# A change to a kernel

A Trainium2 kernel in raw Bass. Each change is traced through the code before it is run; then its result is given, and at the end why.

## The inputs

The reference program's inputs, by name, type and shape:

~~~text
x: float32 [16, 128, 128]
ctx_1024: float32 [16, 77, 128]
L0_attn_Wq: float32 [128, 128]
L0_attn_bq: float32 [128]
L0_attn_Wk: float32 [128, 128]
L0_attn_bk: float32 [128]
L0_attn_Wv: float32 [128, 128]
L0_attn_bv: float32 [128]
L0_attn_Wo: float32 [128, 128]
L0_attn_bo: float32 [128]
L0_attn_rel_table: float32 [129, 8]
L0_xattn_Wq: float32 [128, 1024]
L0_xattn_Wk: float32 [128, 1024]
L0_xattn_Wv: float32 [128, 1024]
L0_xattn_Wo: float32 [1024, 128]
L0_ffn_router_w: float32 [8, 128]
L0_ffn_router_b: float32 [8]
L0_ffn_experts_inter: float32 [7, 128, 512]
L0_ffn_experts_out: float32 [7, 512, 128]
L1_attn_q_w: float32 [128, 128]
L1_attn_k_w: float32 [128, 128]
L1_attn_v_w: float32 [128, 128]
L1_attn_Wq: float32 [16, 16, 8]
L1_attn_Wk: float32 [16, 16, 8]
L1_attn_g_w: float32 [256, 128]
L1_attn_g_b: float32 [256]
L1_attn_base_decay_logits: float32 [16, 16]
L1_attn_out_w: float32 [128, 128]
L1_attn_out_b: float32 [128]
L1_attn_ln_g: float32 [128]
L1_attn_ln_b: float32 [128]
L1_xattn_in_proj_weight: float32 [384, 128]
L1_xattn_in_proj_bias: float32 [384]
L1_xattn_out_proj_weight: float32 [128, 128]
L1_xattn_out_proj_bias: float32 [128]
L1_ffn_w1: float32 [512, 128]
L1_ffn_conv_w: float32 [512, 1, 3]
L1_ffn_conv_b: float32 [512]
L1_ffn_w2: float32 [128, 512]
~~~

## The kernel

This version passes the check below. Parts that the changes do not touch are left out, as marked.

~~~python
from contextlib import ExitStack
import numpy as np
import concourse.bass as bass
from concourse import mybir
F32 = mybir.dt.float32
BF16 = mybir.dt.bfloat16
U32 = mybir.dt.uint32
ALU = mybir.AluOpType
ACT = mybir.ActivationFunctionType
AX = mybir.AxisListType
P = 128
B = 16
C = 77
H = 16
# ... lines 15 to 18 left out
M = 2 * P - 1
RROW = H * M
E = 7
HID = 512
HC = HID // P
CAP = B * P // (E + 1)
SLOTS = E * CAP
R = 16
# ... lines 27 to 32 stand in the diff
PART_A = {"a0_wq": P, "a0_wk": P, "a0_wv": P, "a0_rel": 4 * P, "a0_rel_last": H,
          "a0_bv": P, "a0_bq": 1, "a0_bk": 1, "head8": 4}
PART_K = {"c0_wk": H * XH}
PART_B = {"c0_wv": H * XH, "a0_wo": P, "c0_wq": H * XH, "c0_wo": XC * P, "m_router": E + 1}
PART_L = {"a1_wqs": P, "a1_wk": P, "a1_wks": P, "a1_wv": P, "a1_wg": H * R, "a1_rq": 2 * P, "a1_rk": 2 * P,
          "a1_wo": P, "c1_wq": P, "c1_wk": P, "c1_wv": P, "c1_wo": P, "a1_wq": P}
PART_F = {"f_w1": HID, "f_w2": HC * P}
COLUMNS = {"c1_bq": 1, "c1_bk": 1, "a1_gb": 2, "a1_decay": 2}
# ... lines 41 to 59 left out
ORDER1 = {
    "pe": ("a_t2:1 a_t3:1 b_t1:-1 b_t2:-1 b_t3:-1 a_s:2 keys:2 b_q a_v:1 b_s0 b_s1 a_qkv:4 b_v0:-1 b_v1:-1 "
            "a_out:1 b_out:-1 rel_last:4 b_r:-2 v0 b_lg:-2 rel:4 b_x:1 a_t0:2 a_t1:2 r_rank:-3 b_t0").split(),
    "dve": ("a_t3 b_t1:-2 b_t3:-2 a_m0:1 b_qhi:-1 a_m1:1 b_m0:-1 b_m1:-1 b_l0:-1 b_m2:-1 b_l1:-1 b_l2:-1 a_div "
            "b_norm:-3 b_u0:-2 b_m3:-1 b_u1:-2 a_qkv:3 b_l3:-1 b_sum0:-1 a_add b_rec0:-1 a_st rel_last:3 "
            "b_add:-2 a_ag b_sum1:-1 a_ln r_p1:-4 r_n:-5 b_lg:-3 r_w:-19 r_a:-3 r_b:-4 b_st:-2 r_s:-3 r_p0:-3 "
            "b_rec1:-1 b_ag:-2 v0:-1 a_t1:1 r_rows:-4 r_c:-4").split(),
    "act": ("a_e0:4 b_qlo:2 a_e1:4 a_e2:4 a_v:3 a_qkv:6 b_e0:2 keys:4 b_e1:2 a_e3:4 b_e2:2 b_e3:2 b_r a_ln:3 "
            "v0:2 r_a rel0:6 rel1:6 b_x:3 rel2:6 rel3:6 a_t0:4 b_ln:1 b_t0:2 a_t2:4 b_t2:2").split(),
    "pool": "b_n0:1 b_n1:1 r_send:-9 rel_fill:5".split(),
    "sp": "load_rel:5 store_rel:6".split(),
}
UNTIL1 = 14
TAIL1 = {
    "pe": ("a_t0:12 a_t2:12 rel:14 b_x:13 v0:13 b_s0:12 b_t1:10 a_out:13 b_t2:9 r_rank:13 b_s1:13 r_rank:8 "
# ... lines 75 to 85 left out
            "a_v:11 a_v:12 b_x:10 a_t3:12 b_t0:12 keys:15").split(),
    "dve": ("r_rows:13 b_m3:10 r_w:9 b_t3:9 b_m2:12 b_l2:10 b_m0:12 a_st:11 b_add:11 b_u1:10 b_t3:10 b_u0:9 "
# ... lines 88 to 109 left out
            "a_t1:12 b_u0:11 r_rows:8 b_u1:11 b_ag:10 a_t3:12 r_w:6 b_norm:8").split(),
    "act": ("b_e0:12 b_t2:9 b_t2:10 b_e3:14 b_e3:10 b_t0:14 a_e3:12 b_qlo:10 a_t2:15 a_e0:12 a_qkv:15 a_t2:12 "
# ... lines 112 to 116 left out
            "b_x:15 a_ln:12 b_x:12 b_qlo:13 b_e1:13 a_ln:14 a_v:11 a_e3:13 b_e2:14 b_ln:14 a_e0:15 b_e3:12 "
            "v0:10 v0:15 b_qlo:12 r_a:15 b_ln:8 b_e1:12 b_t2:15 b_x:14 a_v:15 a_e2:15 keys:14 b_t2:13 b_e2:12 "
            "keys:15 a_e1:14 r_a:11 r_a:9 b_e1:10 a_e1:12 b_t2:12 b_ln:12 b_r:9 b_e0:14 a_ln:15 keys:12 a_v:12 "
            "b_t2:11 b_t0:12 b_t0:13 a_e2:12 b_t0:11 a_e2:13 b_e0:11 rel2:15 b_e0:13 b_t0:10 b_e2:11 a_ln:11 "
            "b_r:8").split(),
    "pool": ("rel_fill:14 r_send:5 b_n1:11 r_send:6 r_send:3 b_n0:15 b_n0:13 b_n1:15 r_send:7 r_send:4 r_send:8 "
            "rel_fill:15 b_n0:12 r_send:9 r_send:1 r_send:10 r_send:11 b_n1:13 r_send:12 b_n1:14 r_send:13 "
            "b_n0:14 b_n1:12 r_send:14 b_n0:11 r_send:15 r_send:0 r_send:2").split(),
# ... lines 125 to 138 stand in the diff
BEGUN1 = dict.fromkeys(("a_qkv", "rel", "rel0", "rel1", "rel2", "rel3", "rel_last", "rel_fill"), 2)
BEGUN2 = {**dict.fromkeys(("c_s0", "c_s1", "c_st", "c_ag", "c_ln", "c_norm", "d_x", "d_qk", "d_gv", "d_gates", "d_gate",
                           "d_sig", "d_fade", "d_r0", "d_r1", "d_rope", "d_rank"), 1), "gather": 2}
def rounds(order, until=B + 24, tail=()):
    left = {}
    for i in range(-8, until):
        for entry in order:
            name, _, shift = entry.partition(":")
# ... lines 147 to 154 left out
def decoder(nc, x_in, xT_in, cT_in, w_a, w_k, w_b, w_l, w_f, w_up, w_down, columns, rows, conv, consts, out,
            rel_dram, xg_dram, yg_dram):
    with ExitStack() as ctx:
        def sb(name, shape, dt=F32):
            return ctx.enter_context(nc.sbuf_tensor(name, shape, dt))
        def sem(name):
            return ctx.enter_context(nc.semaphore(name))
        bank = [ctx.enter_context(nc.psum_tensor(f"bank{i}", [P, 512], F32)) for i in range(8)]
# ... lines 163 to 246 left out
        w1e = rext[:, :, :].rearrange("p h m -> p (h m)")[:, 0:E * HID]
# ... lines 248 to 255 left out
        wconv = flat0[:, at:at + 3 * HID].rearrange("p (i n) -> p i n", i=3)
        at += 3 * HID
        scd = flat0[:, at:at + H * P].rearrange("p (h i) -> p h i", h=H)
# ... lines 259 to 263 left out
        qd = kbd[0][:, :, :].rearrange("p (c a) t -> p c a t", c=2)
        kd = kbd[1][:, 0:2, :]
# ... lines 266 to 269 left out
        hqT = oTb[:, 0:2, :].rearrange("p h i -> p (h i)").bitcast(BF16)
        xd = oTb[:, 2, :]
        y2, xb, xb2, xe = (oTb[:, i, :] for i in (3, 4, 5, 6))
        xTd, xTe, oTd, rbe, oTe, qe = oTa[:], xTb[:], xTr[:], rba[:], q[0][:], q[1][:]
        g = [[pTa[:, 3 * k + i, :] for i in range(3)] for k in range(2)]
        pTe = pTb
        dqm = rb[:, 0:4, :].rearrange("p (c a) t -> p c a t", c=2)
        dk, dq = rb[:, 4:6, :], rb[:, 6:8, :]
# ... lines 278 to 285 stand in the diff
        def strip(i):
            return slice(32 * i, 32 * i + 32)
        def half(i):
            return slice(64 * i, 64 * i + 64)
        def heads(v):
            return v.rearrange("p q (a c) -> p q a c", c=40)[:, :, :, 0:DH]
        def by_head(ap):
            return ap.rearrange("p (q a d) -> p q a d", q=4, a=4)
# ... lines 294 to 300 left out
        pre_pool, pre_act, pre_ones = sem("pre_pool"), sem("pre_act"), sem("pre_ones")
# ... lines 302 to 313 left out
        var, inv = ({k: sem(f"{k}_{n}") for k in "abcdDef"} for n in ("var", "inv"))
# ... lines 315 to 324 left out
        w_sum, w_mean, w_ready = (sem(n) for n in ("w_sum", "w_mean", "w_ready"))
        xb_ready = {k: sem(f"xb_{k}") for k in "de"}
        d_qk, d_gv, d_gate0, d_gate1, d_gate, d_faded, d_v, d_rope, d_rank, d_qkd, d_att, d_masked = (sem(n) for n in (
            "d_qk", "d_gv", "d_gate0", "d_gate1", "d_gate", "d_faded", "d_v", "d_rope", "d_rank", "d_qkd", "d_att",
            "d_masked"))
        f_xd, f_xT_ps, f_xT, f_h, f_e, f_e1, f_sig, f_hq, f_hT, f_hT_sb = (sem(n) for n in (
            "f_xd", "f_xT_ps", "f_xT", "f_h", "f_e", "f_e1", "f_sig", "f_hq", "f_hT", "f_hT_sb"))
        def need(eng, s, value):
            if value > 0:
                eng.wait_ge(s, value)
# ... lines 335 to 341 left out
        def _(sp):
# ... lines 343 to 374 left out
            sp.dma_start(cbias, conv[3:4].partition_broadcast(32)).then_inc(ld_conv, 16)
# ... lines 376 to 391 left out
        @block.gpsimd
        def _(pool):
            G = nc.gpsimd
            G.memset(ones[:], 1.0).then_inc(pre_ones, 1)
            G.memset(eps[:], EPS).then_inc(pre_ones, 1)
            for t in va:
                G.memset(t[:], 0.0).then_inc(pre_pool, 1)
            G.memset(nmb[:], 0.0).then_inc(pre_pool, 1)
# ... lines 400 to 407 stand in the diff
                pool.wait_ge(r_mid, 4 * t + 4)
                shape = [P, H, MAX_REL - 1]
                G.tensor_tensor(rext[:, :, 0:MAX_REL - 1], rext[:, :, MAX_REL - 1:MAX_REL].broadcast_to(shape),
                                ones[:, 0:1].unsqueeze(2).broadcast_to(shape), ALU.mult).then_inc(r_left, 1)
                pool.wait_ge(r_lastc, t + 1)
                if t == 0:
                    return
                shape = [P, H, MAX_REL]
                G.tensor_tensor(rext[:, :, MAX_REL - 1 + P:M], rl[:].unsqueeze(2).broadcast_to(shape),
# ... lines 417 to 420 left out
            for t in range(0, B, 4):
                G.tensor_tensor(x_all[:, t:t + 4, :], x_all[:, t:t + 4, :],
                                row("a0_bo").unsqueeze(1).broadcast_to([P, 4, P]), ALU.add).then_inc(xb_ready["d"], 1)
            rel_fill(1)
            def b_even_(j):
                def f(t):
                    pool.wait_ge(recips["b"], 2 * t + 1 + j)
                    part = slice(8 * j, 8 * j + 8)
                    G.tensor_tensor(pB[:, part, :], pB[:, part, :], recb[:, part].unsqueeze(2).broadcast_to([P, 8, C]),
                                    ALU.mult).then_inc(b_even, 1)
                return f
            def send(t):
# ... lines 433 to 435 left out
                for k in range(2):
                    G.indirect_dma_start(
# ... lines 438 to 441 left out
            def gather(t):
# ... lines 443 to 448 left out
                need(pool, var["c"], t - 2)
                for k in range(2):
                    G.indirect_dma_start(
                        out=g[k][t % 3], out_offset=None, in_=yg_dram if t else yg_dram[0:(E + 1) * P], in_offset=bass.IndirectOffsetOnAxis(
                            ap=of_slot[:, 2 * t + k:2 * t + k + 1], axis=0)).then_inc(ld_g[t % 3], 16)
            def d_res(t):
# ... lines 455 to 459 left out
                G.tensor_tensor(xb, x_all[:, t, :], row("a1_bo"), ALU.add).then_inc(xb_ready["d"], 1)
                G.tensor_tensor(xb2, x_all[:, t, :], row("a1_lnb"), ALU.add).then_inc(xb_ready["d"], 1)
            def e_res(t):
                pool.wait_ge(normed["D"], t + 1)
                need(pool, var["e"], t)
                G.tensor_tensor(xe, xD[t % 2], row("c1_bo"), ALU.add).then_inc(xb_ready["e"], 1)
            def d_fade(t):
                pool.wait_ge(d_gate, t + 1)
                G.tensor_tensor(eg, eg, dk, ALU.mult).then_inc(d_faded, 1)
            pool.wait_ge(ld_conv, 32)
            pool.wait_ge(w_ready, 2)
            G.tensor_tensor(wconv, wconv, fw[:, 0:HID].unsqueeze(1).broadcast_to([P, 3, HID]), ALU.mult
                            ).then_inc(w_ready, 1)
# ... lines 473 to 478 left out
        def _(pe):
            def mm(out_, lhsT, rhs, start=True, stop=True):
                return pe.matmul(out_, lhsT, rhs, start=start, stop=stop)
            def idle(b, n):
                for _ in range(n):
                    mm(bank[b][:, 0:2 * P], ones[:], k_sb[:, 0:2 * P])
# ... lines 485 to 495 left out
            def rel_scores(t):
# ... lines 497 to 500 left out
                need(pe, var["a"], t - 2)
                for i in range(4):
                    mm(bank[i][:], q[t % 3][strip(i), :], w("a0_rel")[strip(i), :]).then_inc(r_s, 1)
# ... lines 504 to 514 left out
            def a_scores(t):
# ... lines 516 to 519 left out
                for i in range(4):
                    mm(bank[i][:], q[t % 3][strip(i), :], kbd[t % 3][strip(i), :, :]).then_inc(scores["a"], 1)
            def a_turn(i):
                def f(t):
                    pe.wait_ge(exped["a"], 4 * t + i + 1)
                    if t + 2 < B:
                        pe.wait_ge(r_mid, 4 * (t + 2) + i + 1)
                    need(pe, oT_ready["a"], t)
                    need(pe, var["a"], t)
                    for a in range(4):
                        last = pe.transpose(bank[i][:, a * P:(a + 1) * P], sc[:, 4 * i + a, :], ident)
                    last.then_inc(a_turned, 1)
                return f
            def head_products(ps, v, pT, nk):
                for a in range(4):
                    for s in range(4):
                        mm(ps[strip(s), 0:P], v[0:nk, s, 32 * a:32 * a + 32], pT[0:nk, 4 * s + a, :],
                           start=(a == 0), stop=(a == 3))
            def head_sums(ps, pT, nk):
                for a in range(4):
                    for s in range(4):
                        last = mm(ps[strip(s), P:2 * P], const("onesband", 32 * a, 32 * a + 32)[0:nk, :],
# ... lines 542 to 574 left out
                def f(t):
                    pe.wait_ge(b_qhi if j else b_qlo, t + 1)
                    if j == 0:
                        need(pe, b_pT_act, 2 * t - 1)
                        need(pe, b_pT_dve, 2 * t - 1)
                    for c in range(4 * j, 4 * j + 4):
                        for i in range(2):
                            last = mm(bank[(4 if j else 6) + i][:, (c % 4) * C:(c % 4 + 1) * C], q0[half(i), c, :],
                                      k0[half(i), t, c, :])
                            if c % 4 == 3:
                                last.then_inc(scores["b"], 1)
                return f
            def b_turn(i):
                def f(t):
                    pe.wait_ge(b_even, 2 * t + 1 + i // 2)
                    if i == 0:
                        pe.wait_ge(v_lo, t + 1)
                        if t + 1 < B:
                            pe.wait_ge(xT_ready["a"], t + 2)
                    if i == 1:
                        need(pe, var["b"], t)
                    if i == 2:
                        pe.wait_ge(v_hi, t + 1)
                    if i == 3:
                        need(pe, lg_sb, t - 1)
                        if t - 3 in BATCH_AT and t + 1 < B:
                            pe.wait_ge(r_slots, 2 * sum(1 for b in BATCHES if b[1] <= t - 2) - 1)
                    for a in range(4):
                        last = pe.transpose(bank[(6, 7, 4, 5)[i]][0:C, a * P:(a + 1) * P], pB[:, 4 * i + a, :], ident)
                    last.then_inc(turned, 1)
                return f
            def less_max(ps, ready):
                for a in range(4):
                    for i in range(4):
                        last = mm(ps[i][0:C, a * P:(a + 1) * P], picksel[strip(i), a, :], nmT[strip(i), :],
# ... lines 610 to 614 left out
            def b_values(j):
                def f(t):
                    if t == B - 2 and j == 0:
                        idle(3, 6)
                    pe.wait_ge(b_pT_act, 2 * t + 1 + j)
                    pe.wait_ge(b_pT_dve, 2 * t + 1 + j)
                    if t + 1 < B:
                        pe.wait_ge(maxed["b"], 4 * (t + 1) + 1 + 2 * j)
                    for u in range(2):
                        for v in range(2):
                            for s in range(4):
                                h = 4 * (2 * j + u) + s
                                last = mm(bank[4 if j else 6][strip(s), (2 * u + v) * P:(2 * u + v + 1) * P],
                                          v0[0:C, h, 32 * v:32 * v + 32], pTb[0:C, at_key(h), :])
                    last.then_inc(values["b"], 1)
# ... lines 630 to 645 left out
            def b_r(t):
                if t == B - 1:
                    idle(3, 5)
# ... lines 649 to 656 left out
            def b_lg(t):
                if t == B - 2:
                    idle(3, 3)
                pe.wait_ge(xT_ready["b"], t + 1)
                mm(bank[5][:, P:P + E + 1], xTr[:], w("m_router")).then_inc(logits, 1)
            def rank(t):
# ... lines 663 to 666 left out
                if t >= B - 2:
                    idle(3, 5)
# ... lines 669 to 684 left out
            a_qkv_(0)
            rel_last(0)
            rel_scores(0)
            keys(0, 12)
            a_qkv_(1)
            keys(12, 14)
            rel_last(1)
            rel_scores(1)
# ... lines 693 to 699 stand in the diff
                "b_x": b_x, "b_q": b_q_, "b_s0": b_scores(0), "b_s1": b_scores(1), **{f"b_t{i}": b_turn(i) for i in range(4)},
                "b_v0": b_values(0), "b_v1": b_values(1), "b_out": b_out,
                "v0": v0_, "b_r": b_r, "b_lg": b_lg, "r_rank": rank}, BEGUN1, UNTIL1, TAIL1["pe"])
            pe.wait_ge(ld_wl, 16)
            flat = cT[:, :, :].rearrange("p b j -> p (b j)")
            for i, (lo, hi) in enumerate(((0, 6), (6, 11), (11, 16))):
                mm(bank[i][:, 0:(hi - lo) * C], w("c1_wk"), flat[:, lo * C:hi * C]).then_inc(k0_ps, 1)
            idle(3, 15)
# ... lines 708 to 716 left out
            def m_up_(n):
# ... lines 718 to 721 left out
                for c in range(HC):
                    last = mm(bank[4 + n % 3][:, c * P:(c + 1) * P],
                              w1e[:, n % E * HID + c * P:n % E * HID + (c + 1) * P], xgT[:, n, :])
                last.then_inc(m_up, 1)
            def m_down_(n):
# ... lines 727 to 729 left out
                if n == 1:
                    pe.wait_ge(w_ready, 1)
                need(pe, m_y_dve if n % 2 else m_y_act, n // 2)
                for c in range(HC):
                    last = mm(bank[7 if n % 2 else 3][:, 0:P], hid[n % 4][:, c, :],
                              w2e[:, (n % E * HC + c) * P:(n % E * HC + c + 1) * P], start=(c == 0), stop=(c == HC - 1))
                last.then_inc(m_down, 1)
            def d_x(t):
                pe.wait_ge(normed["c"], t + 1)
                need(pe, var["d"], t)
# ... lines 740 to 746 stand in the diff
            def d_gv_(t):
                pe.wait_ge(xT_ready["c"], t + 1)
                need(pe, oT_ready["d"], t)
                mm(bank[2][:, 0:P], w("a1_wg", 0, P), xTd)
                mm(bank[2][:, P:2 * P], w("a1_wg", P, 2 * P), xTd)
                mm(bank[2][:, 2 * P:3 * P], xTd, w("a1_wv")).then_inc(d_gv, 1)
            def d_rank_(t):
                pe.wait_ge(d_rope, t + 1)
                for i, name in enumerate(("a1_rq", "a1_rk")):
                    for c in range(2):
# ... lines 757 to 779 stand in the diff
                pe.wait_ge(d_masked, 4 * t + 4)
                for a in range(4):
                    for s in range(4):
                        h = 4 * s + a
                        c, i, u = h // 8, h % 8 // 2, h % 2
                        last = mm(bank[2][strip(s), 0:P], vd[:, s, 32 * a:32 * a + 32], scd[:, 4 * i + 2 * c + u, :],
                                  start=(a == 0), stop=(a == 3))
                last.then_inc(values["d"], 1)
            def d_out(t):
                pe.wait_ge(oT_ready["d"], t + 1)
                mm(bank[0][:, 0:P], oTd, w("a1_wo")).then_inc(proj["d"], 1)
            def e_x(t):
# ... lines 792 to 794 left out
            def e_q_(t):
                if t == B - 1:
                    idle(1, 2)
                pe.wait_ge(xT_ready["D"], t + 1)
                mm(bank[3][:, P:2 * P], w("c1_wq"), xTe).then_inc(b_q, 1)
            def e_scores(t):
                pe.wait_ge(b_qlo, B + t + 1)
                need(pe, var["e"], t)
                pe.wait_ge(v_hi, B + t + 1)
                for i in range(4):
                    mm(bank[3 + i][:, 0:4 * C], qe[strip(i), :], k1bd[strip(i), :, t * C:(t + 1) * C]
                       ).then_inc(scores["b"], 1)
            def e_nm(t):
                pe.wait_ge(maxed["b"], 4 * (B + t) + 4)
                pe.transpose(bank[6][:, 3 * P:4 * P], nme[:], ident).then_inc(nm_ps, 1)
            def e_turn(t):
                pe.wait_ge(nm_sb, t + 1)
                for a in range(4):
                    for i in range(4):
                        mm(bank[3 + i][0:C, a * P:(a + 1) * P], k1bd[strip(i), a, t * C:(t + 1) * C], qe[strip(i), :],
                           start=(a == 0), stop=False)
            def e_inj(t):
                less_max(bank[3:7], turned)
            def e_values(t):
                if t == B - 1:
                    idle(1, 4)
# ... lines 821 to 823 left out
            def e_out(t):
                pe.wait_ge(oT_ready["e"], t + 1)
                mm(bank[4][:, 0:P], oTe, w("c1_wo")).then_inc(proj["e"], 1)
            def v1(t):
                pe.wait_ge(exped["b"], 4 * (B + t))
                mm(bank[5][0:C, 0:P], cT[:, t, :], w("c1_wv")).then_inc(v_ps, 1)
            def f_x(t):
                if t >= B - 2:
# ... lines 832 to 837 stand in the diff
                mm(bank[7][:], onesrow[:], cbrow[:], stop=False)
                for i in range(3):
                    last = mm(bank[7][:], xdT[:, i:i + P], wconv[:, i, :], start=False, stop=(i == 2))
                last.then_inc(f_h, 1)
            def f_turn(t):
                if t == B - 1:
                    idle(1, 9)
                pe.wait_ge(f_hq, t + 1)
# ... lines 846 to 848 left out
            def f_down(t):
# ... lines 850 to 856 left out
            for n in range(2 * E):
                if n + 2 < 2 * E:
                    m_up_(n + 2)
                m_down_(n)
                if n == 11:
                    d_x(0)
                if n == 12:
                    d_qk_(0)
                    d_gv_(0)
            d_rank_(0)
            pe.wait_ge(m_y_act, 7)
# ... lines 868 to 874 stand in the diff
        @block.scalar
        def _(act):
            A = nc.scalar
            A.dma_start(wk, w_k).then_inc(ld_keys, 16)
            A.dma_start(k_sb[:], consts).then_inc(ld_c, 16)
            A.dma_start(col_sb[:], columns).then_inc(ld_c, 16)
            A.dma_start(x_all[:], x_in).then_inc(ld_x, 16)
            A.dma_start(wb[:], w_b).then_inc(ld_wb, 16)
# ... lines 883 to 893 left out
                def f(t):
                    if i == 0:
                        need(act, st_rel, 16 * t)
                    act.wait_ge(r_s, 4 * t + i + 1)
                    A.activation(rext[:, 4 * i:4 * i + 4, MAX_REL - 1:MAX_REL - 1 + P],
                                 bank[i][:].rearrange("p (a r) -> p a r", a=4), ACT.Copy).then_inc(r_mid, 1)
# ... lines 900 to 911 left out
                def f(t):
                    act.wait_ge(maxed["a"], 4 * t + i + 1)
                    for h in range(4 * i, 4 * i + 4):
                        last = A.activation(sc[:, h, :], sc[:, h, :], ACT.Exp, bias=nmxa[:, h:h + 1], scale=-1.0)
                    last.then_inc(exped["a"], 1)
                return f
            def a_turn(i):
                def f(t):
                    act.wait_ge(a_turned, 4 * t + i + 1)
                    need(act, values["a"], t)
                    A.activation(pTa[:, 4 * i:4 * i + 4, :], bank[i][:].rearrange("p (a i) -> p a i", a=4), ACT.Copy
                                 ).then_inc(a_pT_act, 1)
                return f
            def head_recips(k, b, dst):
                def f(t):
                    act.wait_ge(values[k], t + 1)
                    step(A.activation(dst, bank[b][:, P:2 * P], ACT.Ln))
                    A.activation(dst, dst, ACT.Exp, scale=-1.0).then_inc(recips[k], 1)
                return f
            def deviation(k):
                def f(t):
                    act.wait_ge(var[k], t + 1)
                    step(A.activation(lnv[k][:], mv[k][:, 1:2], ACT.Ln, bias=eps[:]))
                    A.activation(rstd[k][:], lnv[k][:], ACT.Exp, scale=-0.5).then_inc(inv[k], 1)
                return f
            def copy_T(came, b, dst, ready, lo=0, base=0):
                def f(t):
                    act.wait_ge(came, base + t + 1)
                    A.activation(dst, bank[b][:, lo:lo + P], ACT.Copy).then_inc(ready, 1)
# ... lines 941 to 945 left out
                def f(t):
                    act.wait_ge(turned, 4 * (base + t) + i + 1)
                    A.activation(dst[0:C, 4 * i:4 * i + 4, :], bank[b][0:C, :].rearrange("p (a i) -> p a i", a=4),
                                 ACT.Exp).then_inc(exped["b"], 1)
                return f
            def b_exp(i):
                def f(t):
                    act.wait_ge(maxed["b"], 4 * t + i + 1)
                    part = pB[:, 4 * i:4 * i + 4, :]
                    A.activation(part, part, ACT.Exp).then_inc(exped["b"], 1)
                return f
            def b_turn(i):
                def f(t):
                    act.wait_ge(turned, 4 * t + i + 1)
                    need(act, values["b"], 2 * (t - 1) + 1 + i // 2)
                    A.activation(pTb[0:C, 4 * i:4 * i + 4, :], bank[(6, 7, 4, 5)[i]][0:C, :].rearrange(
                        "p (a i) -> p a i", a=4), ACT.Copy).then_inc(b_pT_act, 1)
# ... lines 963 to 976 left out
            for n in range(12):
                key_chunk(n)
            a_q_(1)
            for n in range(12, 14):
                key_chunk(n)
            for i in range(4):
                rel_mid(i)(1)
            for n in range(14, 18):
# ... lines 985 to 991 stand in the diff
                "a_t0": a_turn(0), "a_t2": a_turn(2), "a_v": head_recips("a", 0, rba[:]), "a_ln": deviation("a"),
                "b_x": copy_T(xT_ps["a"], 6, xTb[:], xT_ready["a"]), "b_qlo": b_qlo_,
                **{f"b_e{i}": b_exp(i) for i in range(4)},
                "b_t0": b_turn(0), "b_t2": b_turn(2), "b_ln": deviation("b"), "v0": v0_,
                "b_r": copy_T(xT_ps["b"], 5, xTr[:], xT_ready["b"]), "r_a": route}, BEGUN1, UNTIL1, TAIL1["act"])
            dlo = C_AT["a1_decay"][0]
            step(A.activation(loglam[:], col_sb[:, dlo:dlo + 2], ACT.Exp, scale=-1.0))
            step(A.activation(nloglam[:], loglam[:], ACT.Ln, bias=1.0))
# ... lines 1000 to 1017 left out
            def d_gates(t):
                act.wait_ge(d_gv, t + 1)
# ... lines 1020 to 1024 left out
                A.activation(heads(vd), by_head(bank[2][:, 2 * P:3 * P]), ACT.Copy).then_inc(d_v, 1)
            def d_sig(t):
                act.wait_ge(d_gate1, t + 1)
                step(A.activation(eg, eg, ACT.Ln, bias=1.0))
                A.activation(eg, eg, ACT.Exp, scale=-1.0).then_inc(d_gate, 1)
# ... lines 1030 to 1032 left out
            def f_exp(t):
                act.wait_ge(f_h, t + 1)
                A.activation(he, bank[7][:], ACT.Exp, scale=-1.0).then_inc(f_e, 1)
            def f_sig_(t):
                act.wait_ge(f_e1, t + 1)
                step(A.activation(he, he, ACT.Ln, bias=1.0))
                A.activation(he, he, ACT.Exp, scale=-1.0).then_inc(f_sig, 1)
            def f_turn(t):
                act.wait_ge(f_hT, t + 1)
                A.activation(hqT, bank[7][:], ACT.Copy, bias=-ROUND).then_inc(f_hT_sb, 1)
            c_ln, d_x = deviation("c"), copy_T(xT_ps["c"], 0, xTd, xT_ready["c"])
# ... lines 1044 to 1046 left out
            for n in range(0, 2 * E, 2):
                if n + 2 < 2 * E:
                    m_hid(n + 2)
                if n == 12:
                    c_ln(0)
                    d_x(0)
                m_y(n)
            d_gates(0)
            d_sig(0)
            run(ORDER2["act"], {
                "c_ln": c_ln, "d_x": d_x, "d_gates": d_gates,
                "d_sig": d_sig, "d_v": copy_T(values["d"], 2, oTd, oT_ready["d"]), "d_ln": deviation("d"),
                "d_ln2": deviation("D"), "e_x": copy_T(xT_ps["D"], 3, xTe, xT_ready["D"]), "e_q": e_q_,
                "e_nm": copy_T(nm_ps, 6, nmTe[:], nm_sb, 3 * P),
                **{f"e_e{i}": exp_T(i, 3 + i, pTe, B) for i in range(4)}, "e_v": head_recips("e", 3, rbe),
                "e_ln": deviation("e"), "f_x": copy_T(f_xT_ps, 7, xdT[:, 1:P + 1], f_xT), "f_exp": f_exp,
                "f_sig": f_sig_, "f_turn": f_turn, "f_ln": deviation("f")}, BEGUN2)
        @block.vector
        def _(dve):
# ... lines 1066 to 1081 left out
            dve.wait_ge(pre_pool, 3)
# ... lines 1083 to 1096 left out
                def f(t):
                    if j == 0:
                        dve.wait_ge(ld_rel[t % 2], 32 * (t // 2 + 1))
                    for i in (2 * j, 2 * j + 1):
                        dve.wait_ge(scores["a"], 4 * t + i + 1)
                        for a in range(4):
                            h = 4 * i + a
                            last = V.tensor_tensor_reduce(
                                out=sc[:, h, :], in0=bank[i][:, a * P:(a + 1) * P], in1=rel[:, t % 2, h, :], scale=-1.0,
                                scalar=FAR, op0=ALU.add, op1=ALU.min, accum_out=nmxa[:, h:h + 1])
                        last.then_inc(maxed["a"], 1)
                return f
            def a_turn(i):
                def f(t):
                    dve.wait_ge(a_turned, 4 * t + i + 1)
                    need(dve, values["a"], t)
                    V.tensor_copy(pTa[:, 4 * i:4 * i + 4, :], bank[i][:].rearrange("p (a i) -> p a i", a=4)
                                  ).then_inc(a_pT_dve, 1)
                return f
            def divide(k, b, rec, dst):
                def f(t):
                    dve.wait_ge(recips[k], t + 1)
                    V.tensor_tensor(dst, bank[b][:, 0:P], rec, ALU.mult).then_inc(oT_ready[k], 1)
                return f
            def stats_(k):
                def f(t):
                    past(f"{k}_add", t)
                    keep(f"{k}_st", t, V.bn_stats(stats[k][:], y[k.lower()][:]))
                return f
            def moments(k):
                def f(t):
                    past(f"{k}_st", t)
                    V.bn_aggr(mv[k][:], stats[k][:]).then_inc(var[k], 1)
                return f
            def add(k, b, other):
                def f(t):
                    dve.wait_ge(proj[k], t + 1)
                    need(dve, normed["D" if k == "d" else k], t)
                    keep(f"{k}_add", t, V.tensor_tensor(y[k][:], bank[b][:, 0:P], other(t), ALU.add))
                return f
            def norm(k, dst, ready):
                def f(t):
                    dve.wait_ge(inv[k], t + 1)
                    V.tensor_scalar(dst(t), y[k][:], mv[k][:, 0:1], rstd[k][:, 0:1], ALU.subtract, ALU.mult
                                    ).then_inc(ready, 1)
                return f
            def a_norm(t):
                need(dve, var["b"], t - 2)
# ... lines 1145 to 1149 left out
                def f(t):
                    dve.wait_ge(scores["b"], 4 * (base + t) + i + 1)
                    V.tensor_reduce(nmb[:, 32 * i:32 * i + 4], bank[b][:, 0:4 * C].rearrange("p (a j) -> p a j", a=4),
                                    AX.X, ALU.max, negate=True).then_inc(maxed["b"], 1)
                return f
            def b_max(i):
                def f(t):
                    dve.wait_ge(scores["b"], 4 * t + i + 1)
                    keep(f"b_m{i}", t, V.tensor_reduce(
                        nmxb[:, 4 * i:4 * i + 4], bank[(6, 7, 4, 5)[i]][:, 0:4 * C].rearrange("p (a j) -> p a j", a=4),
                        AX.X, ALU.max, negate=True))
                return f
            def b_less(i):
                def f(t):
                    past(f"b_m{i}", t)
                    need(dve, turned, 4 * (t - 1) + i + 1)
                    V.tensor_tensor(pB[:, 4 * i:4 * i + 4, :], bank[(6, 7, 4, 5)[i]][:, 0:4 * C].rearrange(
                        "p (a j) -> p a j", a=4), nmxb[:, 4 * i:4 * i + 4].unsqueeze(2).broadcast_to([P, 4, C]), ALU.add
                        ).then_inc(maxed["b"], 1)
                return f
            def b_sum(j):
                def f(t):
                    dve.wait_ge(exped["b"], 4 * t + 2 + 2 * j)
                    keep(f"b_sum{j}", t, V.tensor_reduce(sumb[:, 8 * j:8 * j + 8], pB[:, 8 * j:8 * j + 8, :], AX.X, ALU.add))
                return f
            def b_recips(j):
                def f(t):
                    past(f"b_sum{j}", t)
                    need(dve, b_even, 2 * (t - 1) + 1 + j)
                    V.reciprocal(recb[:, 8 * j:8 * j + 8], sumb[:, 8 * j:8 * j + 8]).then_inc(recips["b"], 1)
                return f
            def b_turn(i):
                def f(t):
                    dve.wait_ge(turned, 4 * t + i + 1)
                    need(dve, values["b"], 2 * (t - 1) + 1 + i // 2)
                    V.tensor_copy(pTb[0:C, 4 * i:4 * i + 4, :], bank[(6, 7, 4, 5)[i]][0:C, :].rearrange(
                        "p (a i) -> p a i", a=4)).then_inc(b_pT_dve, 1)
                return f
            def b_out(j):
                def f(t):
                    dve.wait_ge(values["b"], 2 * t + j + 1)
                    V.tensor_copy(oTb[:, 4 * j:4 * j + 4, :], bank[4 if j else 6][:].rearrange(
                        "p (c i) -> p c i", c=4)).then_inc(oT_ready["b"], 1)
# ... lines 1193 to 1213 left out
            def r_soft(t):
                if t not in BATCH_AT:
                    return
                lo, hi, n, nth = batch(t)
                part, rows_ = slice(lo, hi), slice(0, n)
                dve.wait_ge(r_exp, nth)
# ... lines 1220 to 1222 left out
            def r_pick_(k):
                def f(t):
                    if t not in BATCH_AT:
                        return
                    lo, hi, n, nth = batch(t)
                    part, rows_ = slice(lo, hi), slice(0, n)
                    rev = const("rev").unsqueeze(1).broadcast_to([P, n, E + 1])
                    past("r_p0" if k else "r_s", t)
                    left = r_ok[:, rows_, :] if k else lg[:, part, :]
                    step(V.tensor_reduce(topw[:, k, part], left, AX.X, ALU.max))
                    step(V.tensor_tensor(r_t[:, rows_, :], left, wide(topw[:, k, part], n), ALU.is_equal))
                    step(V.tensor_tensor(r_t[:, rows_, :], r_t[:, rows_, :], rev, ALU.mult))
                    step(V.tensor_reduce(r_c1[:, rows_], r_t[:, rows_, :], AX.X, ALU.max))
                    last = V.tensor_tensor(one_hot[:, k, part, :], rev, wide(r_c1[:, rows_], n), ALU.is_equal)
                    if k == 0:
                        step(last)
                        last = V.scalar_tensor_tensor(out=r_ok[:, rows_, :], in0=one_hot[:, 0, part, :], scalar=-2.0,
                                                      in1=left, op0=ALU.mult, op1=ALU.add)
                    keep(f"r_p{k}", t, last)
                return f
            def r_both(t):
                if t not in BATCH_AT:
                    return
                lo, hi, n, nth = batch(t)
# ... lines 1247 to 1252 left out
            def r_count(t):
                if t not in BATCH_AT:
                    return
                lo, hi, n, nth = batch(t)
                if nth == len(BATCHES):
                    return
                dve.wait_ge(r_pick, nth)
                step(V.tensor_reduce(r_u8[:], picked[:, lo:hi, :].rearrange("p s e -> p e s"), AX.X, ALU.add))
                V.tensor_tensor(cum[:, nth, :], cum[:, nth - 1, :], r_u8[:], ALU.add).then_inc(r_cum, 1)
            def r_rows(t):
                if t not in BATCH_AT:
                    return
                lo, hi, n, nth = batch(t)
# ... lines 1266 to 1268 left out
                dve.wait_ge(r_rank, nth)
                dve.wait_ge(r_pick, nth)
# ... lines 1271 to 1273 left out
                at = mark(V.tensor_tensor(r_slot[:, rows_, :], ranks, each("base"), ALU.add))
# ... lines 1275 to 1281 left out
            def r_slots_(t):
                if t not in BATCH_AT:
                    return
                lo, hi, n, nth = batch(t)
# ... lines 1286 to 1295 left out
            def r_pass(t):
                if t not in BATCH_AT:
                    return
                lo, hi, n, nth = batch(t)
                part = slice(lo, hi)
                dve.wait_ge(r_slots, 2 * nth - 1)
# ... lines 1302 to 1306 left out
                V.scalar_tensor_tensor(out=wpass[:, part], in0=r_u[:, 0, part], scalar=1.0, in1=r_u[:, 1, part],
                                       op0=ALU.add, op1=ALU.add).then_inc(r_slots, 1)
            a_kv_(0)
            rel_last(0)
            dve.wait_ge(r_lastc, 1)
            dve.wait_ge(pre_ones, 1)
            V.tensor_tensor(rext[:, :, MAX_REL - 1 + P:M], rl[:].unsqueeze(2).broadcast_to([P, H, MAX_REL]),
                            ones[:, 0:1].unsqueeze(2).broadcast_to([P, H, MAX_REL]), ALU.mult).then_inc(r_right, 1)
# ... lines 1315 to 1321 stand in the diff
            run(ORDER1["dve"], {
                "a_qkv": a_kv_, "rel_last": rel_last, "a_m0": a_max(0), "a_m1": a_max(1), "a_t1": a_turn(1),
                "a_t3": a_turn(3), "a_div": divide("a", 0, rba[:], oTa[:]),
                "a_add": add("a", 1, lambda t: x_all[:, t, :]), "a_st": stats_("a"), "a_ag": moments("a"), "a_ln": a_norm,
                "b_qhi": b_qhi_, **{f"b_m{i}": b_max(i) for i in range(4)},
                **{f"b_l{i}": b_less(i) for i in range(4)},
                "b_t1": b_turn(1), "b_t3": b_turn(3), "b_sum0": b_sum(0), "b_sum1": b_sum(1), "b_rec0": b_recips(0), "b_rec1": b_recips(1),
                "b_u0": b_out(0), "b_u1": b_out(1), "b_add": add("b", 7, lambda t: x1[t % 3][:]),
# ... lines 1330 to 1333 left out
            for i, (lo, hi) in enumerate(((0, 6), (6, 11), (11, 16))):
# ... lines 1335 to 1341 left out
            step(V.tensor_reduce(wabs[:, 0:1], fw[:, 0:HID], AX.X, ALU.add, apply_absolute_value=True))
            V.tensor_reduce(wabs[:, 1:2], fw[:, HID:2 * HID], AX.X, ALU.add, apply_absolute_value=True).then_inc(w_sum, 1)
# ... lines 1344 to 1356 left out
            def mean_sizes():
                dve.wait_ge(w_mean, 1)
                V.tensor_scalar(wmean[:], bank[7][:, 0:2], 1.0 / (P * HID), 1e-5, ALU.mult, ALU.max).then_inc(w_ready, 1)
                dve.wait_ge(w_ready, 1)
                step(V.reciprocal(wscale[:], wmean[:]))
            def ternary(i):
                part = fw[:, i * HID:(i + 1) * HID]
# ... lines 1364 to 1367 left out
                else:
                    V.tensor_scalar(w2q, part, -1.0, None, ALU.max).then_inc(w_ready, 1)
            def decay():
                dve.wait_ge(pre_act, 1)
                for c in range(2):
                    for a in range(2):
                        V.tensor_scalar(dqm[:, c, a, :], dq[:, c, :], const("head16", a, a + 1), None, ALU.mult)
                step(V.tensor_scalar(dk, dk, DH ** -0.5, None, ALU.mult))
            def bias_parts():
                dve.wait_ge(ld_conv, 32)
                step(V.tensor_scalar(cbias, cbias, const("third", 0, 1)[0:32, :], None, ALU.mult))
                for i in (1, 2):
# ... lines 1380 to 1386 stand in the diff
            def c_s0(t):
                if t % 4 == 2 and t + 2 < B:
                    pass_by(t + 2)
                dve.wait_ge(ld_g[t % 3], 32 * (t // 3 + 1))
                need(dve, normed["c"], t)
                keep("c_s0", t, V.scalar_tensor_tensor(out=y["c"][:], in0=g[0][t % 3], scalar=gate[:, 0, t:t + 1],
                                                       in1=x_all[:, t, :], op0=ALU.mult, op1=ALU.add))
            def c_s1(t):
                past("c_s0", t)
                keep("c_add", t, V.scalar_tensor_tensor(out=y["c"][:], in0=g[1][t % 3], scalar=gate[:, 1, t:t + 1],
                                                        in1=y["c"][:], op0=ALU.mult, op1=ALU.add))
            def d_turned(i):
                def f(t):
                    dve.wait_ge(d_qk, t + 1)
                    need(dve, d_rope, t)
                    dst, table = ((t1, "cos"), (t2, "sin"))[i]
                    keep(f"d_r{i}", t, V.tensor_tensor(dst, bank[1][:, i * 2 * P:(i + 1) * 2 * P].rearrange(
                        "p (a t) -> p a t", a=2), const(table).unsqueeze(1).broadcast_to([P, 2, P]), ALU.mult))
                return f
            def d_rope_(t):
                past("d_r0", t, "d_r1")
                V.tensor_tensor(qk, t1, t2, ALU.add).then_inc(d_rope, 1)
            def d_queries(t):
                dve.wait_ge(d_rank, t + 1)
                V.tensor_tensor(qd, bank[0][:, 0:2 * P].rearrange("p (c t) -> p c t", c=2).unsqueeze(2)
                                .broadcast_to([P, 2, 2, P]), dqm, ALU.mult).then_inc(d_qkd, 1)
            def d_keys(t):
                dve.wait_ge(d_rank, t + 1)
# ... lines 1415 to 1424 stand in the diff
            def d_out(t):
                dve.wait_ge(xb_ready["d"], 4 + 2 * t + 2)
                add("d", 0, lambda t: xb)(t)
            def d_n0(t):
                dve.wait_ge(inv["d"], t + 1)
                keep("d_n0", t, V.scalar_tensor_tensor(out=y2, in0=y["d"][:], scalar=mv["d"][:, 0:1], in1=row("a1_lng"),
                                                       op0=ALU.subtract, op1=ALU.mult))
            def d_n1(t):
# ... lines 1433 to 1439 left out
            def e_out(t):
                dve.wait_ge(xb_ready["e"], t + 1)
                add("e", 4, lambda t: xe)(t)
            def v1(t):
# ... lines 1444 to 1446 left out
            def amount(k, c0, i):
                def f(t):
                    if i == 0:
                        if k == "f_i":
                            dve.wait_ge(normed["e"], t + 1)
                            need(dve, f_xd, t)
                        else:
                            past("f_silu", t)
                        ins = V.tensor_reduce(scol[:, c0:c0 + 1], xE[t % 2][:] if k == "f_i" else fs, AX.X, ALU.max,
                                              apply_absolute_value=True)
                    elif i == 1:
                        past(f"{k}0", t)
                        ins = V.tensor_scalar(scol[:, c0 + 1:c0 + 2], scol[:, c0:c0 + 1], 1e-5, 1.0 / QMAX, ALU.max,
                                              ALU.mult)
                    else:
                        past(f"{k}1", t)
                        ins = V.reciprocal(scol[:, c0 + 2:c0 + 3], scol[:, c0 + 1:c0 + 2])
                    keep(f"{k}{i}", t, ins)
# ... lines 1465 to 1472 left out
            def f_silu(t):
                dve.wait_ge(f_sig, t + 1)
                keep("f_silu", t, V.tensor_tensor(fs, bank[7][:], he, ALU.mult))
            def f_q3(t):
                past("f_q2", t)
                V.tensor_scalar(ftmp, fs, scol[:, 5:6], ROUND, ALU.mult, ALU.add).then_inc(f_hq, 1)
            def f_q4(t):
                past("f_q1", t)
                keep("f_q4", t, V.tensor_scalar(scol[:, 6:7], scol[:, 4:5], wmean[:, 1:2], None, ALU.mult))
            def f_down(t):
# ... lines 1483 to 1493 left out
            def f_clamp(t):
# ... lines 1495 to 1503 left out
            for n in range(1, 2 * E, 2):
# ... lines 1505 to 1516 left out
                if n == 9:
                    c_s0(0)
                    c_s1(0)
# ... lines 1520 to 1524 left out
            run(ORDER2["dve"], {
                "c_s0": c_s0, "c_s1": c_s1, "c_norm": c_norm, "d_gate": d_gate_, "f_clamp": f_clamp,
                "d_r0": d_turned(0), "d_r1": d_turned(1), "d_rope": d_rope_, "d_q": d_queries, "d_k": d_keys,
                **{f"d_m{i}": d_mask(i) for i in range(4)}, "d_add": d_out, "d_n0": d_n0, "d_n1": d_n1, "d_norm": d_norm,
                **{f"e_m{i}": row_max(i, 3 + i, B) for i in range(4)}, "e_div": divide("e", 3, rbe, oTe), "e_add": e_out,
                "e_norm": norm("e", lambda t: xE[t % 2][:], normed["e"]), "v1": v1,
                **{f"f_i{i}": amount("f_i", 0, i) for i in range(3)}, "f_i3": f_i3, "f_i4": f_i4, "f_silu": f_silu,
                **{f"f_q{i}": amount("f_q", 3, i) for i in range(3)}, "f_q3": f_q3, "f_q4": f_q4, "f_add": f_down,
# ... lines 1533 to 1558 left out
def kernel(**inputs):
# ... lines 1560 to 1610 left out
    arrays = {
# ... lines 1612 to 1615 left out
        "w_down": by_rows(g["L0_ffn_experts_out"].reshape(E * HID, P)),
        "columns": np.concatenate([cols[k] for k in COLUMNS], axis=1),
        "rows": np.concatenate([rws[k] for k in ROWS]),
        "conv": np.concatenate([g["L1_ffn_conv_w"].reshape(HID, 3).T, g["L1_ffn_conv_b"].reshape(1, HID)], axis=0),
# ... lines 1620 to 1631 left out
~~~

## The check

Each version is built for the chip and then run in the instruction-level simulator with its race detector on. The run must end, and the outputs must be finite and agree with the reference within bounds. A version can fail by a data race, a semaphore race, a deadlock, NaN or inf, wrong values, a read of memory that it has not written, or a refusal by the build. The simulator fills memory that was never written with NaN and refuses most reads of bytes that still belong to an earlier tile. The race detector takes semaphore waits and drains, with what follows from them, as order. Queue order serves between TensorE's matmuls and transposes, except in the row-tile case below; on another engine it does not order a compute instruction's write after an earlier compute instruction's read, whatever the distance. It also counts as data races, when nothing orders them, two engines on one PSUM bank and 32-partition quadrant, reads included; two matmuls from different row tiles of one tiling mode into one bank and quadrant; and two Pool instructions in which different Q7 cores both read or both write the same 16 partitions, the cores being counted from each operand's start partition. A wait on an engine's compute instruction covers its earlier compute instructions. Most reads of SBUF or PSUM bytes last written under another tensor's name are refused, padding included.

## Change 1, to the kernel above

~~~diff
--- before.py
+++ after.py
@@ -27,6 +27,7 @@
 MID = P // 2
 EPS = 1e-5
 EXP_MAX = 1e18
+D_BANKS = ((3, 7), (0, 1), (1, 2), (2, 0))
 FAR = 3e38
 ROUND = 1.5 * 2.0 ** 23
 QMAX = 127.0
@@ -125,14 +126,14 @@
     "sp": "load_rel:15 store_rel:14 load_rel:14 store_rel:15".split(),
 }
 ORDER2 = {
-    "pe": ("v1 f_turn:-2 e_out:-1 d_qk:1 e_x d_gv:1 f_down:-2 e_q d_rank:1 f_x:-1 e_s f_up:-1 e_nm d_s01:1 "
-            "e_st d_s3:1 e_inj d_v:1 d_out:1 e_v d_x:2").split(),
-    "dve": ("f_clamp:-1 d_m2:1 d_m3:1 f_silu:-1 c_s0:2 f_q0:-1 c_s1:2 c_st:2 c_ag:2 f_q1:-1 d_add:1 f_q2:-1 "
+    "pe": ("v1 f_turn:-2 e_out:-1 d_qk:1 e_x d_gv:1 f_down:-2 e_q d_rank:1 e_s e_nm d_s:1 "
+            "e_st f_x:-1  e_inj f_up:-1 d_v:1 d_out:1 e_v d_x:2").split(),
+    "dve": ("f_clamp:-1 f_silu:-1 c_s0:2 f_q0:-1 c_s1:2 c_st:2 c_ag:2 f_q1:-1 d_add:1 f_q2:-1 "
             "d_st:1 d_ag:1 c_norm:2 f_q3:-1 f_q4:-1 d_n0:1 d_n1:1 D_st:1 D_ag:1 e_div v1:1 d_norm:1 e_add e_st "
             "e_ag d_r1:2 e_norm d_r0:2 f_i0 d_rope:2 f_i1 f_add:-1 f_i2 f_st:-1 f_i3 f_ag:-1 f_i4 f_norm:-1 "
-            "d_gate:2 d_q:2 e_m0:1 e_m1:1 e_m2:1 e_m3:1 d_k:2 d_m0:2 d_m1:2").split(),
-    "act": ("e_e2 d_v:1 e_e3 c_ln:2 d_ln:1 e_v d_x:2 d_ln2:1 f_turn:-1 e_ln e_x:1 d_gates:2 e_q:1 f_ln:-1 f_x "
-            "d_sig:2 e_nm:1 f_exp f_sig e_e0:1 e_e1:1").split(),
+            "d_gate:2 d_q:2 e_m0:1 e_m1:1 e_m2:1 e_m3:1 d_k:2 d_m0:2 d_m1:2 d_m2:2 d_m3:2").split(),
+    "act": ("e_e2 e_e3 c_ln:2 d_ln:1 e_v d_x:2 d_ln2:1 f_turn:-1 e_ln e_x:1 d_gates:2 e_q:1 f_ln:-1 d_sig:2 "
+            "e_nm:1 d_v:2 f_x f_exp f_sig e_e0:1 e_e1:1").split(),
     "pool": "gather:2 e_res d_res:2 d_fade:2".split(),
     "sp": "f_store:2".split(),
 }
@@ -278,8 +279,8 @@
         ve, vd = va[0:2], va[2]
         nme, nmTe = nmb, nmT
         xE, xD = x1[0:2], [pTa[:, 6 + i, :] for i in range(2)]
-        onesrow = sb("onesrow", [32, P], BF16)
-        cbrow = sb("cbrow", [32, HID], BF16)
+        onesrow = sb("onesrow", [P, P], BF16)
+        cbrow = sb("cbrow", [P, HID], BF16)
         cbias = scd[0:32, 0:4, :].rearrange("p h t -> p (h t)")
         cpart = scd[0:32, 4:6, :].rearrange("p h t -> p (h t)").bitcast(BF16)
         scol = sb("scol", [P, 8])
@@ -400,8 +401,9 @@
             G.memset(cum[:, 0, :], 0.0).then_inc(pre_pool, 1)
             G.memset(xdT[:], 0.0).then_inc(pre_pool, 1)
             G.memset(onesrow[:], 1.0).then_inc(pre_pool, 1)
+            G.memset(cbrow[:], 0.0).then_inc(pre_pool, 1)
             G.memset(sc[:], 0.0).then_inc(pre_pool, 1)
-            pool.wait_ge(pre_pool, 8)
+            pool.wait_ge(pre_pool, 9)
             G.dma_start(xg_dram[0:SLOTS].rearrange("(n p) d -> p n d", p=P), sc[:, 0:2 * E, :]).then_inc(st_zero, 16)
             G.dma_start(yg_dram[0:P], sc[:, 0, :]).then_inc(st_zero, 16)
             def rel_fill(t):
@@ -693,7 +695,7 @@
             keys(14, 18)
             pe.wait_ge(ld_c, 48)
             pe.wait_ge(pre_ones, 2)
-            pe.wait_ge(pre_pool, 8)
+            pe.wait_ge(pre_pool, 9)
             run(ORDER1["pe"], {
                 "a_qkv": a_qkv_, "rel": rel_scores, "rel_last": rel_last,
                 "keys": last_keys, "a_s": a_scores, **{f"a_t{i}": a_turn(i) for i in range(4)}, "a_v": a_values, "a_out": a_out,
@@ -740,7 +742,7 @@
                 pe.transpose(bank[0][:, 0:P], x_all[:, t, :], ident).then_inc(xT_ps["c"], 1)
             def d_qk_(t):
                 pe.wait_ge(xT_ready["c"], t + 1)
-                need(pe, d_masked, 4 * t)
+                need(pe, d_masked, 4 * t - 2)
                 for i, name in enumerate(("a1_wq", "a1_wk", "a1_wqs", "a1_wks")):
                     last = mm(bank[1][:, i * P:(i + 1) * P], w(name), xTd)
                 last.then_inc(d_qk, 1)
@@ -757,23 +759,17 @@
                         last = mm(bank[0][:, (2 * i + c) * P:(2 * i + c + 1) * P], w(name, c * P, (c + 1) * P),
                                   qk[:, i, :])
                 last.then_inc(d_rank, 1)
-            def d_s01(t):
+            def d_scores(t):
                 if t == 0:
                     idle(6, 8)
                 pe.wait_ge(d_qkd, 2 * t + 2)
                 pe.wait_ge(d_v, t + 1)
+                need(pe, var["f"], t - 2)
                 for c in range(2):
-                    for i, b in enumerate((1, 2, 0)):
+                    for i, b in D_BANKS:
                         last = mm(bank[b][:, c * 2 * P:(c + 1) * 2 * P], kd[strip(i), c, :], qd[strip(i), c, :, :])
                         if c:
                             last.then_inc(d_att, 1)
-            def d_s3(t):
-                if t == 0:
-                    idle(6, 1)
-                pe.wait_ge(d_masked, 4 * t + 1)
-                for c in range(2):
-                    last = mm(bank[1][:, c * 2 * P:(c + 1) * 2 * P], kd[strip(3), c, :], qd[strip(3), c, :, :])
-                last.then_inc(d_att, 1)
             def d_values(t):
                 if t == 0:
                     idle(6, 1)
@@ -832,6 +828,8 @@
                     idle(1, 6 if t == B - 1 else 2)
                 pe.wait_ge(f_xd, t + 1)
                 need(pe, var["f"], t)
+                if t + 2 < B:
+                    pe.wait_ge(d_masked, 4 * (t + 2) + 1)
                 pe.transpose(bank[7][:, 0:P], xd, ident).then_inc(f_xT_ps, 1)
             def f_up(t):
                 pe.wait_ge(f_xT, t + 1)
@@ -868,7 +866,7 @@
             pe.wait_ge(m_y_dve, 7)
             pe.wait_ge(w_ready, 4)
             run(ORDER2["pe"], {
-                "d_x": d_x, "d_qk": d_qk_, "d_gv": d_gv_, "d_rank": d_rank_, "d_s01": d_s01, "d_s3": d_s3,
+                "d_x": d_x, "d_qk": d_qk_, "d_gv": d_gv_, "d_rank": d_rank_, "d_s": d_scores,
                 "d_v": d_values, "d_out": d_out, "e_x": e_x, "e_q": e_q_, "e_s": e_scores, "e_nm": e_nm,
                 "e_st": e_turn, "e_inj": e_inj, "e_v": e_values, "e_out": e_out, "v1": v1, "f_x": f_x, "f_up": f_up,
                 "f_turn": f_turn, "f_down": f_down}, BEGUN2)
@@ -985,7 +983,7 @@
                 key_chunk(n)
             act.wait_ge(ld_c, 48)
             act.wait_ge(pre_ones, 2)
-            act.wait_ge(pre_pool, 8)
+            act.wait_ge(pre_pool, 9)
             run(ORDER1["act"], {
                 "keys": last_keys,
                 "a_qkv": a_q_, **{f"rel{i}": rel_mid(i) for i in range(4)}, **{f"a_e{i}": a_exp(i) for i in range(4)},
@@ -1315,7 +1313,7 @@
             a_kv_(1)
             rel_last(1)
             dve.wait_ge(ld_c, 48)
-            dve.wait_ge(pre_pool, 8)
+            dve.wait_ge(pre_pool, 9)
             V.tensor_scalar(ngb[:], col_sb[:, C_AT["a1_gb"][0]:C_AT["a1_gb"][1]], -1.0, None, ALU.mult)
             dve.wait_ge(xb_ready["d"], 4)
             dve.wait_ge(st_zero, 32)
@@ -1380,7 +1378,7 @@
                     step(V.tensor_copy(cpart, cbias))
                     step(V.scalar_tensor_tensor(out=cbias, in0=cpart, scalar=const("third", i, i + 1)[0:32, :], in1=cbias,
                                                 op0=ALU.mult, op1=ALU.add))
-                V.tensor_copy(cbrow[:], cbias).then_inc(w_ready, 1)
+                V.tensor_copy(cbrow[0:32, :], cbias).then_inc(w_ready, 1)
             def pass_by(t):
                 step(V.tensor_tensor(x_all[:, t:t + 4, :], x_all[:, t:t + 4, :],
                                      wpass[:, t:t + 4].unsqueeze(2).broadcast_to([P, 4, P]), ALU.mult))
@@ -1415,10 +1413,11 @@
                 dve.wait_ge(d_faded, t + 1)
                 V.tensor_tensor(kd, bank[0][:, 2 * P:4 * P].rearrange("p (c t) -> p c t", c=2), eg, ALU.mult
                                 ).then_inc(d_qkd, 1)
-            def d_mask(i):
-                def f(t):
-                    dve.wait_ge(d_att, 4 * t + i + 1)
-                    V.tensor_tensor(scd[:, 4 * i:4 * i + 4, :], bank[(1, 2, 0, 1)[i]][:].rearrange(
+            def d_mask(nth):
+                i, b = D_BANKS[nth]
+                def f(t):
+                    dve.wait_ge(d_att, 4 * t + nth + 1)
+                    V.tensor_tensor(scd[:, 4 * i:4 * i + 4, :], bank[b][:].rearrange(
                         "p (a t) -> p a t", a=4), const("causal").unsqueeze(1).broadcast_to([P, 4, P]), ALU.mult
                         ).then_inc(d_masked, 1)
                 return f
~~~

### Trace

1. Hunks in diff order.
 - `D_BANKS` pairs strips 3, 0, 1, 2 with PSUM banks 7, 1, 2, 0.
 - `ORDER2` pe: `d_s01`/`d_s3` become `d_s:1`; `f_x:-1` and `f_up:-1` move behind `e_st`, ahead of `d_v:1`. dve: all four `d_m` stand at shift 2. act: `d_v:1` near the head becomes `d_v:2`, between `e_nm:1` and `f_x`.
 - `onesrow`, `cbrow` grow from 32 to 128 partitions.
 - Pool gains `G.memset(cbrow[:], 0.0)`; four waits on `pre_pool` go from 8 to 9.
 - `d_qk_` waits for `d_masked` 4t-2 instead of 4t.
 - `d_scores` replaces two functions and adds a wait on `var["f"]` at t-2.
 - `f_x` gains a wait on `d_masked` at 4(t+2)+1.
 - The PE name table follows.
 - `cbrow[0:32, :]` is the bias copy's destination.
 - `d_mask(nth)` takes strip and bank from `D_BANKS`.

2. Does `pre_pool` reach 9? Increments: three `va` tiles (`ve, vd = va[0:2], va[2]`), `nmb`, `cum`, `xdT`, `onesrow`, `cbrow`, `sc`: 3+1+1+1+1+1+1 = 9. The pool's own wait comes before the DMA that reads `sc`, and the memset of `sc` is the ninth. The earlier `dve.wait_ge(pre_pool, 3)` still names the `va` memsets, since the new one comes after them. The count holds.

3. Are the wider bias operands initialized? `onesrow[:]` is set to 1.0 on all 128 partitions, `cbrow` to 0 on all 128, then rows 0 to 31 get `cbias`. DVE writes those rows after its wait for 9, so the memset is ordered before. The product `mm(bank[7][:], onesrow[:], cbrow[:], stop=False)` now contracts 128 rows, of which 96 add zero: the same sum. It also becomes a full-height tile, like the three `wconv` matmuls after it. A 32-row tensor already occupied its bytes on every partition, so space does not grow.

4. Do different row tiles meet in one bank in `d_scores`? For c=0 the pairs are strip 3 to bank 7, 0 to 1, 1 to 2, 2 to 0; c=1 repeats the same pairs in columns 256 to 511. Each bank sees one row tile only. `d_att` rises in order nth 0 to 3, and `d_mask(nth)` waits 4t+nth+1 and reads `bank[b]` of the same pair. Destination `scd[:, 4*i:4*i+4]` still goes by strip i, which `d_values` indexes as `4 * i + 2 * c + u`. Consistent.

5. Is `d_masked` 4t-2 enough before `d_qk_` overwrites bank 1? Bank 1 is nth 1, whose mask for t-1 brings the count to 4(t-1)+2 = 4t-2. Exact. Bank 2 in `d_gv_(t)`: `need(pe, oT_ready["d"], t)` implies `d_values(t-1)`, which waited for 4(t-1)+4. Bank 0 in `d_rank_(t)`: `d_rope` t+1 is a DVE increment issued behind the masks of t-1 (`d_m3:2` ends the previous DVE round), and a wait covers that engine's earlier instructions.

6. Bank 7 sharing. `d_scores(t)` in PE round i = t-1 follows `f_down(i-2)` = f item t-3, and `var["f"]` at t-2 means items 0 to t-3 are through their statistics. Then `f_x(i-1)`, item t-2, waits `d_masked` at 4t+1, the mask that reads bank 7. For t=2: `f_x(0)` waits for 9, supplied by `d_m0(2)` in DVE round 0, which needs `d_att` 9 from `d_s(2)`, earlier in PE round 1. No conflict, no cycle there.

7. Now the moved entries. `rounds` walks `for i in range(-8, until)` and each entry's shift; the body is left out, but `range(-8, ...)`, `until=B + 24` and shifts such as `r_w:-19` fit t = i + shift. Question: does the act position of `d_v:2` before `f_x` agree with the PE order?
 - PE round 1: ... `d_s(2)`, `e_st(1)`, `f_x(0)`, `e_inj(1)`, `f_up(0)`, then `d_v(2)`, `d_out(2)`.
 - ACT round 0: ... `d_sig(2)`, `e_nm(1)`, `d_v(2)`, then `f_x(0)`, `f_exp(0)`.

8. The lines. ACT's `d_v` is `copy_T(values["d"], 2, oTd, oT_ready["d"])`, which begins `act.wait_ge(came, base + t + 1)`: at t=2, `values["d"]` >= 3. The third increment is `last.then_inc(values["d"], 1)` at the end of PE's `d_values(2)`. On PE that follows `f_up(0)`, whose first line is `pe.wait_ge(f_xT, t + 1)`, so `f_xT` >= 1. The only printed increment of `f_xT` is ACT's `"f_x": copy_T(f_xT_ps, 7, xdT[:, 1:P + 1], f_xT)`, at t=0, which stands behind ACT's `d_v(2)`.
 So PE at `f_up(0)` waits for ACT `f_x(0)`; ACT is held at `d_v(2)`, waiting for PE `d_values(2)`; and that sits behind `f_up(0)`.

9. Can anything break this ring? Each engine's sequencer takes its waits in program order; the Trainium skill's TensorE page lets the array pull only weight loads ahead, with matmuls in program order. `BEGUN2` lists neither `d_v`, `f_x` nor `f_up`, so none was run ahead of the rounds. `idle` only adds matmuls. A hidden prior increment of `f_xT` would be needed; none is printed, and the semaphore is named for this copy. In the old order ACT had `d_v:1`, so `f_x(0)` in round 0 came ahead of `d_v(2)` in round 1, and PE had `f_up` ahead of `d_v` without a ring. The new ACT place asks for `d_v` ahead of `f_up` on PE.

10. Would earlier trips get through? ACT `d_v(0)` in round -2 and `d_v(1)` in round -1 have no f item ahead: PE rounds -1 and 0 hold `f_up(-2)` and `f_up(-1)`, which do not exist. So the first two pass and the first real f item stops. Middle trips would have the same ring: PE `f_up(i-1)` before `d_v(i+1)`, ACT the reverse.

11. Remaining: `d_r0`, `d_r1` and the masks on DVE stay in an order that the PE serves; `d_m2:2 d_m3:2` need `d_att` 4t+3 and 4t+4, both raised in the single `d_scores`. No separate stop there.

12. Weighing: the bank, bias and counter changes hold together. The cycle PE `f_up(0)` / ACT `d_v(2)` is met on every schedule, in PE round 1, before any output of the second layer's last stage is stored. The forecast is a hang, with no earlier race found on the printed lines.

Verdict before the run: it deadlocks (chance of passing: 3 in 100).

### Result

The version deadlocked.

~~~text
DeadlockException: Deadlock detected!
simulate(): machine quiescent with 56 timeline(s) still parked — deadlock:
  core 0 I-11323: parked on SemWait { wait: SyncWait { sync_type: semaphore, id: 248, ant_name: Some("f_e"), wait_mode: sem_ge_imm, wait_value: Some(1), wait_reg: None }, receive_overhead_ns: 7 }
  core 0 I-223: parked on SemWait { wait: SyncWait { sync_type: semaphore, id: 192, ant_name: Some("f_normed"), wait_mode: sem_ge_imm, wait_value: Some(1), wait_reg: None }, receive_overhead_ns: 0 }
  core 0 I-4773: parked on SemWait { wait: SyncWait { sync_type: semaphore, id: 246, ant_name: Some("f_xT"), wait_mode: sem_ge_imm, wait_value: Some(1), wait_reg: None }, receive_overhead_ns: 29 }
[cut]
~~~

## Trying a fix

Step 8 found this ring. The `f_xT` park at 1 is PE in `f_up(0)`; `f_e` and `f_normed` at 1 are likely downstream, and ACT's line is cut. ACT must run `f_x` before `d_v:2`, matching PE's retained order `f_up:-1`, `d_v:1`.

~~~diff
--- before.py
+++ after.py
@@ -134,5 +134,5 @@
             "d_gate:2 d_q:2 e_m0:1 e_m1:1 e_m2:1 e_m3:1 d_k:2 d_m0:2 d_m1:2 d_m2:2 d_m3:2").split(),
     "act": ("e_e2 e_e3 c_ln:2 d_ln:1 e_v d_x:2 d_ln2:1 f_turn:-1 e_ln e_x:1 d_gates:2 e_q:1 f_ln:-1 d_sig:2 "
-            "e_nm:1 d_v:2 f_x f_exp f_sig e_e0:1 e_e1:1").split(),
+            "e_nm:1 f_x d_v:2 f_exp f_sig e_e0:1 e_e1:1").split(),
     "pool": "gather:2 e_res d_res:2 d_fade:2".split(),
     "sp": "f_store:2".split(),
~~~

ACT `f_x(0)` now needs only PE `f_x(0)`, which stands behind `e_st(1)` and waits for mask count 9; DVE reaches that without `d_v(2)`. Then `f_up(0)` and both `d_v(2)` entries can proceed. `oTd` and bank 2 keep their `oT_ready["d"]` guards, and no count or space changes. A hidden wait in `f_down`, or a race on shared bank 7 that the stop concealed, remains the main risk, smaller than the evidence for the cure. Chance of passing: 86 in 100.

The patched version passed the check.

The pass confirms that the ring is gone and that no second fault shows in the simulator; the patched version was not run on a chip. It cures the fault: both `d_v` entries stay in one overlapped schedule, and only ACT's place for `d_v:2` ahead of `f_x` is given up. The cause's "must run `f_x` before `d_v:2`" holds only with PE's order kept. Moving PE's `d_v:1` ahead of `f_up:-1` would also break this ring, but was not run.

## Why change 1 failed

Two engines that wait on each other must meet the paired entries in compatible order, since each takes its waits in program order. Before the change PE already had `f_up:-1` ahead of `d_v:1`; ACT's `d_v:1` near its head protected it, because that item came up one round later, behind the `f_x` that PE needed.

A chip would hang too (not run): the PSUM page makes ScalarE's queue strict FIFO, and the hang page names unsatisfiable semaphore waits as a cause.

The trace in hindsight. The forecast was right, and steps 7 and 8 decided it. The shift rule in step 7 rested on the left-out body of `rounds`; the parked wait and the pass after one moved entry agree with it. Step 9's doubt about a hidden increment of `f_xT` is settled, since the count never reached 1. The patched version keeps the bank, bias and counter changes of steps 2 to 6, so those raise no report in the simulator.

To carry over. When an entry's shift or place changes in one engine's order list, expand the first rounds in which every item exists, and check that two engines which wait on each other meet the paired items in compatible order, here `f_x`/`f_up` and `d_v`.
